# A change to a kernel

A Trainium2 kernel in raw Bass. Each change is traced through the code before it is run; then its result is given, and at the end why.

## The inputs

From the reference program:

~~~python
kernel_name = 'mk_decoder_preln_d2_seqx_r8_5e5c4a'
~~~

The reference program's inputs, by name, type and shape:

~~~text
x: float32 [4, 256, 256]
ctx_512: float32 [4, 256, 64]
L0_attn_q_w: float32 [2048, 256]
L0_attn_q_b: float32 [2048]
L0_attn_k_w: float32 [2048, 256]
L0_attn_k_b: float32 [2048]
L0_attn_v_w: float32 [2048, 256]
L0_attn_v_b: float32 [2048]
L0_attn_a_w: float32 [16, 256]
L0_attn_a_b: float32 [16]
L0_attn_b_w: float32 [16, 256]
L0_attn_b_b: float32 [16]
L0_attn_og_w: float32 [2048, 256]
L0_attn_o_w: float32 [256, 2048]
L0_attn_o_b: float32 [256]
L0_xattn_W_k: float32 [64, 64]
L0_xattn_b_k: float32 [64]
L0_xattn_ln_gamma: float32 [256]
L0_xattn_ln_beta: float32 [256]
L0_ffn_U: float32 [8, 256, 64]
L0_ffn_V: float32 [8, 64, 256]
L0_ffn_W1: float32 [256, 256]
L0_ffn_b1: float32 [256]
L0_ffn_W2: float32 [256, 8]
L0_ffn_b2: float32 [8]
L1_attn_Wqkv_w: float32 [768, 256]
L1_attn_Wqkv_b: float32 [768]
L1_attn_out_w: float32 [256, 256]
L1_attn_out_b: float32 [256]
L1_xattn_Wq: float32 [2048, 256]
L1_xattn_w_kc_q: float32 [16, 128, 192]
L1_xattn_w_kc_kv: float32 [16, 128, 64]
L1_xattn_W_qr: float32 [16, 192, 64]
L1_xattn_W_kr: float32 [16, 64, 64]
L1_xattn_Wo: float32 [256, 2048]
L1_ffn_w_gate: float32 [256, 8]
L1_ffn_w_gate_up: float32 [8, 256, 256]
L1_ffn_w_down: float32 [8, 128, 256]
L1_ffn_w_sh_gate_up: float32 [256, 1024]
L1_ffn_w_sh_down: float32 [512, 256]
~~~

## The kernel

This version passes the check below. Parts that the changes do not touch are left out, as marked.

~~~python
from contextlib import ExitStack, contextmanager
import concourse.bass as bass
from concourse import mybir
F32 = mybir.dt.float32
F32R = mybir.dt.float32r
ALU = mybir.AluOpType
ACT = mybir.ActivationFunctionType
AX_X = mybir.AxisListType.X
ds = bass.ds
P = 128
B, S, D = 4, 256, 256
T = B * S
NT = T // P
KT = D // P
TB = S // P
# ... lines 16 to 37 left out
def ln_before(s, b):
    return 2 * B + WOVEN.index((s, b)) if s in (2, 3) else B * s + b
# ... lines 40 to 123 left out
def decoder(nc, a, out, stages=6):
    ctx = ExitStack()
    with ctx:
# ... lines 127 to 130 left out
        bank = [ctx.enter_context(nc.psum_tensor(f"bank{n}", [P, 512], F32)) for n in range(8)]
        X = sb("X", [P, NT, D])
        HN = sb("HN", [P, NT, D])
        HT = sb("HT", [P, KT, T])
# ... lines 135 to 138 left out
        ln_var = sb("ln_var", [P, NT])
        ln_r = sb("ln_r", [P, NT])
        ln_t = sb("ln_t", [P, NT])
        ln_rstd = sb("ln_rstd", [P, NT])
        ln_none = sb("ln_none", [P, 1])
        half = sb("half", [P, 2 * NT])
        big = sb("big", [P, 16384])
        work = sb("work", [P, 9216])
        o_w = sb("o_w", [P, H0, D])
        b_w = sb("b_w", [P, KT, H0])
        bb_row = sb("bb_row", [P, H0])
        ob_row = sb("ob_row", [P, D])
        mask = sb("mask", [P, P])
        beta = sb("beta", [P, NT, H0])
        bt = work[:, 7 * T:7 * T + 6 * NT * H0].rearrange("p (n c) -> p n c", n=6)
        norm = sb("norm", [P, 4, 2 * NT])
        sumsq = sb("sumsq", [P, 2, 2, NT])
        outT = big[:, :].rearrange("p (h t) -> p h t", h=H0)
        qkT = work[:, 0:2 * T].rearrange("p (n t) -> p n t", n=2)
        qk_tok = work[:, 2 * T:3 * T].rearrange("p (t c) -> p t c", t=4)
        attn = work[:, 3 * T:4 * T].rearrange("p (t i) -> p t i", t=NT)
        v_tok = work[:, 4 * T:6 * T].rearrange("p (j t d) -> p j t d", j=2, t=NT)
        gate = work[:, 6 * T:8 * T].rearrange("p (j t d) -> p j t d", j=2, t=NT)
        tanh_g = work[:, 8 * T:8 * T + 256].rearrange("p (n d) -> p n d", n=2)
        qkv_b = work[:, 8 * T + 256:9 * T].rearrange("p (j c) -> p j c", j=2)
        gated = HN[:, 0:NT // 2, :].rearrange("p (t o) d -> p t o d", t=NT // 2).rearrange("p t o (u d) -> p (t o u) d", u=2)
        w_new = HN[:, NT // 2:NT, :].rearrange("p t d -> p (t d)")
        w_first = o_w[:, 0:KT * 4 * D0 // D, :].rearrange("p h d -> p (h d)")
        sq_out = sb("sq_out", [P, 2, D0])
        PJ = bank[0:3]
        TQ = bank[3][:, :].rearrange("p (n t) -> p n t", n=2)
        SC = [b[:, :].rearrange("p (t i) -> p t i", t=4) for b in bank[4:6]]
        OV = [b[:, :].rearrange("p (t d) -> p t d", t=4) for b in bank[6:8]]
        PRB = bank[6][:, 0:NT * H0]
        ctx_tok = work[:, 3 * T:3 * T + NT * XC].rearrange("p (t c) -> p t c", t=NT)
        ctxT = work[0:XC, 2 * T:3 * T]
        wk_T = sb("wk_T", [XC, XC])
        bk_col = sb("bk_col", [XC, 1])
        bk_row = sb("bk_row", [P, XC])
        kvT = sb("kvT", [XC, T])
        kv = sb("kv", [P, NT, XC])
        cos_k = work[:, 0:2 * XC].rearrange("p (t c) -> p t c", t=TB)
        sin_k = work[:, 2 * XC:4 * XC].rearrange("p (t c) -> p t c", t=TB)
        rot_k = work[:, 4 * XC:4 * XC + NT * XC].rearrange("p (t c) -> p t c", t=NT)
        lat2 = work[:, 5 * T:6 * T].rearrange("p (t c) -> p t c", t=NT)
        lat = sb("lat", [P, NT, XC])
        latT = sb("latT", [P, T])
        x_sim = work[:, 0:1024].rearrange("p (n t j) -> p n t j", n=2, t=TB)
        x_e = work[:, 1024:2048].rearrange("p (n t j) -> p n t j", n=2, t=TB)
        x_oT = work[0:XC, 2048:2560].rearrange("p (n i) -> p n i", n=2)
        x_stat = sb("x_stat", [P, TB, 6])
        x_mv = sb("x_mv", [P, TB, 2])
        x_v = sb("x_v", [P, 4, TB])
        x_nm = sb("x_nm", [P, 2, TB])
        x_sum = sb("x_sum", [P, 2, TB])
        x_rc = sb("x_rc", [P, TB])
        XO = bank[4]
        XS = bank[5][:, :].rearrange("p (t j) -> p t j", t=TB)
        f_b1 = sb("f_b1", [P, KT])
        f_w2 = sb("f_w2", [P, KT, FK])
        f_b2 = sb("f_b2", [P, FK])
        f_h = work[:, 2560:3072].rearrange("p (m t) -> p m t", m=KT)
        f_vx = work[:, 3072:4096].rearrange("p (m t) -> p m t", m=FM)
        f_ax = work[:, 4096:5120].rearrange("p (m t) -> p m t", m=FM)
        f_aT = work[0:FK, 5120:5376]
        f_al = sb("f_al", [P, 4, TB, FK])
        f_st = sb("f_st", [P, 3, TB])
        FH = bank[0][:, :].rearrange("p (m t) -> p m t", m=KT)
        FL = bank[1][:, 0:TB * FK].rearrange("p (t k) -> p t k", t=TB)
# ... lines 208 to 214 stand in the diff
        kc_kv = big[:, 8192:8192 + H2 * XC].rearrange("p (h c) -> p h c", h=H2)
        qr_T = big[0:R2, 9216:9216 + H2 * Q2].rearrange("p (h q) -> p h q", h=H2)
        kr_T = big[0:R2, 12288:12288 + H2 * XC].rearrange("p (h c) -> p h c", h=H2)
        a_b = sb("a_b", [P, 6])
        a_bs = sb("a_bs", [P, 6])
        a_par = sb("a_par", [P, 2])
        aob_row = sb("aob_row", [P, D])
        a_q = work[:, 0:512].rearrange("p (m t) -> p m t", m=KT)
        a_k = work[:, 512:1536].rearrange("p (o m t) -> p o m t", o=2, m=KT)
        a_qn = big[:, 8192:8704].rearrange("p (m t) -> p m t", m=KT)
        a_kn = big[:, 8704:9728].rearrange("p (o m t) -> p o m t", o=2, m=KT)
        a_vT = work[:, 1536:2048].rearrange("p (m t) -> p m t", m=KT)
        a_v = work[:, 2048:2048 + TB * H1 * P].rearrange("p (l h c) -> p l h c", l=TB, h=H1)
        a_vd = [work[:, 2048 + n * HM * P:2048 + n * HM * P + HM * (P + D1)].rearrange("p (h c) -> p h c", h=HM)[:, :, 0:D1]
                for n in range(TB * KT)]
        a_p = work[:, 6272:7808].rearrange("p (n t s) -> p n t s", n=3, t=TB)
        a_cT = HN[:, TB:2 * TB, :]
        a_pT = HN[:, 2 * TB:4 * TB, :].rearrange("p (n l) t -> p n l t", n=2)
        a_nm = sb("a_nm", [P, 3, TB])
        a_sum = sb("a_sum", [P, 3, TB])
        a_rc = sb("a_rc", [P, 3, TB])
        AS = [b[:, :].rearrange("p (t s) -> p t s", t=TB) for b in (bank[2], bank[3], bank[0])]
        AT = [b[:, :].rearrange("p (l t) -> p l t", l=TB) for b in bank[4:6]]
        AC = bank[6:8]
        AB = bank[1][:, :].rearrange("p (m t) -> p m t", m=KT)
        l_q = work[:, 0:1024]
        l_rot = work[0:QH, 1024:3072].rearrange("p (o t) -> p o t", o=2)
        l_pr = work[0:QH, 3072:5120].rearrange("p (n t) -> p n t", n=4)
        l_p = work[:, 6144:7168].rearrange("p (n t l) -> p n t l", n=2, t=TB)
        l_pT = work[:, 7680:8192].rearrange("p (l t) -> p l t", l=TB)
        l_cT = big[:, 8192:16384].rearrange("p (m t) -> p m t", m=H2 // 2)
        g_now = work[0:QH, 8192:8192 + 8 * XC].rearrange("p (o j n c) -> p o j n c", o=2, j=2, n=2)
        l_nm = sb("l_nm", [P, 2, TB])
        l_sum = sb("l_sum", [P, 2, TB])
        l_rc = sb("l_rc", [P, 2, TB])
        LR = bank[2:4]
        LU = bank[4]
        LS = bank[5][:, :].rearrange("p (t l) -> p t l", t=TB)
        LT = bank[6][:, :].rearrange("p (l t) -> p l t", l=TB)
        LC = bank[7][:, :].rearrange("p (n t) -> p n t", n=2)
        e_gate = sb("e_gate", [P, KT, E6])
        e_rev = sb("e_rev", [P, E6])
        e_gu = big[:, 0:4096].rearrange("p (k e f) -> p k e f", k=KT, e=E6)
        e_sgu = big[:, 4096:6144].rearrange("p (k f) -> p k f", k=KT)
        e_dn = big[:, 6144:8192].rearrange("p (e d) -> p e d", e=E6)
        e_r = work[:, 4096:4096 + 6 * NT * E6].rearrange("p (n t e) -> p n t e", n=6, t=NT)
        e_s = sb("e_s", [P, 6, NT])
        e_comb = sb("e_comb", [P, NT, E6])
        e_th = work[:, 2048:2560].rearrange("p (n t) -> p n t", n=2)
        e_sg = work[:, 2560:3072].rearrange("p (n t) -> p n t", n=2)
        e_act = work[:, 3072:3584].rearrange("p (n t) -> p n t", n=2)
        EG = [b[:, :].rearrange("p (g t) -> p g t", g=2) for b in bank[0:2]]
        EY = [b[:, :].rearrange("p (t d) -> p t d", t=TB) for b in bank[2:4]]
        ES = bank[4:6]
        EL = bank[6][:, 0:NT * E6].rearrange("p (t e) -> p t e", t=NT)
        def passing(stack, name, shape, dt=F32):
            return stack.enter_context(nc.sbuf_tensor(name, shape, dt))
        with ExitStack() as early:
            H_hi, H_lo = passing(early, "H_hi", [P, KT, T], F32R), passing(early, "H_lo", [P, KT, T], F32R)
            W_hi, W_lo = [passing(early, n, [P, 2, KT, 4 * D0], F32R) for n in ("W_hi", "W_lo")]
        w5 = sb("w5", [P, 2, KT * K2 + Q2])
        e_sdn = sb("e_sdn", [P, SF, D])
        cos_q = sb("cos_q", [QH, 2, S])
        sin_q = sb("sin_q", [QH, 2, S])
        Gw = sb("Gw", [QH, 2, H2, XC])
        with ExitStack() as mid:
            f_wvu = passing(mid, "f_wvu", [P, 2048])
            gam_row = passing(mid, "gam_row", [P, S])
            bet_row = passing(mid, "bet_row", [P, S])
# ... lines 284 to 316 left out
        ln_tr = sem("ln_tr")
        ln_ht = sem("ln_ht")
# ... lines 319 to 357 left out
        xo_ok = sem("xo_ok")
# ... lines 359 to 365 left out
        fh_ok = sem("fh_ok")
# ... lines 367 to 377 left out
        fo_read = sem("fo_read")
# ... lines 379 to 437 left out
        def _(sp):
# ... lines 439 to 490 left out
            for b in range(B):
                if stages < 6:
                    sp.wait_ge({1: o_read, 2: ln_h, 3: fo_read, 4: ao_read, 5: lf_read}[stages], {1: NT, 2: 2 * B + B, 3: B, 4: B, 5: NT}[stages])
# ... lines 494 to 498 left out
        def _(pool):
# ... lines 500 to 502 left out
            def ln_power(s, b, place=None):
                at = TB * b if place is None else place
                pool.wait_ge(ln_ve, ln_before(s, b) + 1)
# ... lines 506 to 536 left out
            if stages >= 3:
# ... lines 538 to 548 left out
                pool.wait_ge(fo_read, B)
# ... lines 550 to 612 left out
        def _(v):
# ... lines 614 to 626 left out
            def ln_apply(s, b, place=None):
                at = TB * b if place is None else place
                two = slice(at, at + TB)
                v.wait_ge(ln_pw, ln_before(s, b) + 1)
# ... lines 631 to 745 left out
                mask_scores(H0 - 1, n)
            for n in range(2):
                gate_out(H0 - 1, 1, n, True)
            def similarity(b):
                n = b % 2
                v.wait_ge(xs_mm, b + 1)
                if b >= 2:
                    v.wait_ge(xs_exp, b - 1)
                for t in range(TB):
                    ins = nc.vector.bn_stats(x_stat[:, t, :], XS[:, t, :])
                link(ins)
                for t in range(TB):
                    ins = nc.vector.bn_aggr(x_mv[:, t, :], x_stat[:, t, :])
                link(ins)
                nc.vector.tensor_scalar(x_v[:, 0, :], x_mv[:, :, 1], X0_EPS, None, ALU.add).then_inc(xs_ve, 1)
                for t in range(TB):
                    ins = nc.vector.scalar_tensor_tensor(out=x_sim[:, n, t, :], in0=XS[:, t, :],
                                                         scalar=x_mv[:, t, 0:1], in1=gam_row[:, :],
                                                         op0=ALU.subtract, op1=ALU.mult)
                ins.then_inc(xs_free, 1)
                v.wait_ge(xs_pw, b + 1)
                link(nc.vector.scalar_tensor_tensor(out=x_v[:, 2, :], in0=x_v[:, 1, :], scalar=-0.5, in1=x_v[:, 1, :],
                                                    op0=ALU.mult, op1=ALU.mult))
                link(nc.vector.tensor_tensor(x_v[:, 2, :], x_v[:, 2, :], x_v[:, 0, :], ALU.mult))
                link(nc.vector.scalar_tensor_tensor(out=x_v[:, 3, :], in0=x_v[:, 2, :], scalar=1.5, in1=x_v[:, 1, :],
                                                    op0=ALU.add, op1=ALU.mult))
                for t in range(TB):
                    ins = nc.vector.scalar_tensor_tensor(out=x_sim[:, n, t, :], in0=x_sim[:, n, t, :],
                                                         scalar=x_v[:, 3, t:t + 1], in1=bet_row[:, :],
                                                         op0=ALU.mult, op1=ALU.add)
                link(ins)
                nc.vector.tensor_reduce(x_nm[:, n, :], x_sim[:, n], AX_X, ALU.max, negate=True).then_inc(xs_nm, 1)
            def attend_context(b):
                n = b % 2
                v.wait_ge(xs_exp, b + 1)
                link(nc.vector.reciprocal(x_rc[:, :], x_sum[:, n, :]))
                for t in range(TB):
                    ins = nc.vector.scalar_tensor_tensor(out=X[:, TB * b + t, :], in0=x_e[:, n, t, :],
                                                         scalar=x_rc[:, t:t + 1], in1=X[:, TB * b + t, :],
                                                         op0=ALU.mult, op1=ALU.add)
                link(ins)
            def mixture(b):
                wide = [P, TB, FK]
                lg, ex, al = f_al[:, 0], f_al[:, 1], f_al[:, 2]
                v.wait_ge(fl_mm, b + 1)
                link(nc.vector.tensor_tensor(lg, FL, f_b2[:, :].unsqueeze(1).broadcast_to(wide), ALU.add))
                link(nc.vector.tensor_reduce(f_st[:, 0, :], lg, AX_X, ALU.max))
                nc.vector.tensor_tensor(lg, lg, f_st[:, 0, :].unsqueeze(2).broadcast_to(wide), ALU.subtract).then_inc(fl_ex, 1)
                v.wait_ge(fl_e, b + 1)
                link(nc.vector.tensor_reduce(f_st[:, 1, :], ex, AX_X, ALU.add))
                link(nc.vector.reciprocal(f_st[:, 2, :], f_st[:, 1, :]))
                nc.vector.tensor_tensor(al, ex, f_st[:, 2, :].unsqueeze(2).broadcast_to(wide), ALU.mult).then_inc(fl_al, 1)
            def weigh(b):
                for n in range(2):
                    v.wait_ge(fa_mm, 2 * b + n + 1)
                    v.wait_ge(fx_ok, 2 * b + n + 1)
                    nc.vector.tensor_tensor(f_ax[:, 2 * n:2 * n + 2, :], f_vx[:, 2 * n:2 * n + 2, :], FA[n],
                                            ALU.mult).then_inc(fa_ok, 1)
                v.wait_ge(fo_mm, b + 1)
                nc.vector.tensor_tensor(X[:, TB * b:TB * b + TB, :], X[:, TB * b:TB * b + TB, :], FO, ALU.add).then_inc(fo_read, 1)
                v.wait_ge(fo_read, b + 1)
            v.wait_ge(x_bias, 1)
            v.wait_ge(ld_2, 32)
            for t in range(NT):
                v.wait_ge(o_mm, t + 1)
                nc.vector.tensor_tensor(X[:, t, :], X[:, t, :], bank[t % 2][:, 0:D], ALU.add).then_inc(o_read, 1)
                if t % TB == TB - 1:
                    v.wait_ge(o_read, t + 1)
                    ln_rows(1, t // TB)
                    if t // TB >= 2:
# ... lines 816 to 828 stand in the diff
                v.wait_ge(av_tr, b + 1)
                if after:
                    v.wait_ge(ac_mm, KT * b)
                for n in range(TB * KT):
                    ins = nc.vector.tensor_copy(a_vd[n], bank[1][:, n * P:n * P + P].rearrange("p (h c) -> p h c", h=HM))
                ins.then_inc(av_ok, 1)
            def next_keys(b):
                v.wait_ge(a_ok, 3 * b + 2)
                nc.vector.tensor_copy(a_k, a_kn).then_inc(a_now, 1)
            def heads(b, between, more):
                for n in range(H1 + 2):
                    if n < H1:
                        v.wait_ge(as_mm, H1 * b + n + 1)
                        nc.vector.tensor_reduce(a_nm[:, n % 3, :], AS[n % 3], AX_X, ALU.max, negate=True).then_inc(as_nm, 1)
                    if n == 0:
                        value_rows(b, between)
                    if 1 <= n <= H1:
                        v.wait_ge(as_exp, H1 * b + n)
                        nc.vector.reciprocal(a_rc[:, (n - 1) % 3, :], a_sum[:, (n - 1) % 3, :]).then_inc(as_rc, 1)
                    if n == H1 - 1 and more:
                        next_keys(b + 1)
                    if n >= 2 and n % 2:
                        v.wait_ge(at_mm, H1 * b + n - 1)
                        nc.vector.tensor_copy(a_pT[:, 1], AT[1]).then_inc(at_od, 1)
                    if n == LN_AT and between:
                        attend_self(b - 1)
                    if n == LN_AT + 1 and between:
                        ln_stats(4, b - 1, 0)
                    if n == LN_AT + 2 and between:
                        ln_apply(4, b - 1, 0)
            def attend_self(b):
                v.wait_ge(ao_mm, b + 1)
                xb = X[:, ds(TB * b, TB), :]
                link(nc.vector.tensor_tensor(xb, xb, AB, ALU.add))
                v.sem_inc(ao_read, 1)
            if stages >= 4:
                v.wait_ge(ld_4, 16 * 7)
                nc.vector.tensor_scalar(a_bs[:, 0:2], a_b[:, 0:2], D1 ** -0.5, None, ALU.mult)
                nc.vector.tensor_scalar(a_bs[:, 2:4], a_b[:, 2:4], a_par[:, 0:1], None, ALU.mult)
                nc.vector.tensor_scalar(a_bs[:, 4:6], a_b[:, 2:4], a_par[:, 1:2], None, ALU.mult).then_inc(consts, 1)
                v.wait_ge(x_bias, 2)
                next_keys(0)
                heads(0, False, True)
                with nc.vector.Fori(1, B - 1) as b, link.over(b, 1, B - 1, 6):
                    heads(b, True, True)
                heads(B - 1, True, False)
                attend_self(B - 1)
                ln_rows(4, B - 1, 0)
            def rotate(r, part, after):
                if part == 0:
                    v.wait_ge(lb_mm, r + 1)
                    if after:
                        v.wait_ge(lb_add, r)
                products = ((0, cos_q[:, 0]), (1, sin_q[:, 0]), (1, cos_q[:, 1]), (0, sin_q[:, 1]))
                for n in (2 * part, 2 * part + 1):
                    src, table = products[n]
                    ins = nc.vector.tensor_tensor(l_pr[:, n, :].rearrange("p (b s) -> p b s", b=2),
                                                  LR[src][0:QH, :].rearrange("p (b s) -> p b s", b=2),
                                                  table.unsqueeze(1).broadcast_to([QH, 2, S]), ALU.mult)
                ins.then_inc(lb_rot, 1)
            def row_max(u, n):
                v.wait_ge(ls_mm, u + 1)
                nc.vector.tensor_reduce(l_nm[:, n % 2, :], LS, AX_X, ALU.max, negate=True).then_inc(ls_nm, 1)
            def query_lo(p, r):
                j, c = r // 2, r % 2
                upper, cols = slice(XC, 2 * XC), slice(512 * c, 512 * c + 512)
                v.wait_ge(lu_hi, 4 * p + r + 1)
                nc.vector.tensor_tensor(l_u[upper, j, cols], LU[upper, :], l_u[upper, j, cols].bitcast(F32),
                                        ALU.subtract).then_inc(lu_ok, 1)
# ... lines 898 to 997 left out
        def _(act):
            def ln_columns(s, b, src):
                act.wait_ge(ln_tr, ln_before(s, b) + 1)
                nc.scalar.copy(HT[:, :, ds(S * b, S)], src[:, :].rearrange("p (k t) -> p k t", k=KT)).then_inc(ln_ht, 1)
# ... lines 1002 to 1006 left out
            for b in range(B):
# ... lines 1008 to 1015 left out
                ln_columns(0, b, bank[6 + b % 2])
                act.wait_ge(ln_ht, b + 1)
# ... lines 1018 to 1040 left out
                                         scale=0.5).then_inc(tanh_done, 1)
                    if t:
                        squares(h, j, t - 1, after)
                    if t in (3, 5, 7):
                        columns(h, (t - 3) // 2)
                    if after and t == 0:
                        columns(h - 1, 3)
                    if more and t == 1:
                        weights_hi(h + 1, 1 - j, after)
                    if after > 1 and t == 4:
                        head_out(h - 2)
                squares(h, j, NT - 1, after)
            head_columns(0, 0, 0, True)
            for n in range(2):
                act.wait_ge(lat_mm, n + 1)
                nc.scalar.copy(latT[:, 512 * n:512 * n + 512], bank[4 + n][:, :]).then_inc(latT_ok, 1)
            z, m, u, w, lw, c = [bt[:, n, :] for n in range(6)]
            act.wait_ge(bt_abs, 1)
            nc.scalar.activation(u, c, ACT.Exp, scale=-1.0).then_inc(bt_exp, 1)
            act.wait_ge(bt_w, 1)
            nc.scalar.activation(lw, w, ACT.Ln).then_inc(bt_ln, 1)
            head_columns(1, 1, 1, True)
            with nc.scalar.Fori(1, H0 // 2 - 1) as i:
                for j in range(2):
                    head_columns(2 * i + j, j, 2, True)
            head_columns(H0 - 2, 0, 2, True)
            head_columns(H0 - 1, 1, 2, False)
            columns(H0 - 1, 3)
            head_out(H0 - 2)
            head_out(H0 - 1)
            def context_out(b):
                act.wait_ge(xo_mm, b + 1)
                nc.scalar.activation(x_oT[:, b % 2, :], XO[0:XC, 0:S], ACT.Copy, scale=X0_SCALE).then_inc(xo_ok, 1)
            def context_exp(b):
                n = b % 2
                act.wait_ge(xs_nm, b + 1)
                for t in range(TB):
                    ins = nc.scalar.activation(x_e[:, n, t, :], x_sim[:, n, t, :], ACT.Exp, bias=x_nm[:, n, t:t + 1],
                                               accum_out=x_sum[:, n, t:t + 1])
                ins.then_inc(xs_exp, 1)
            def hidden(b):
                act.wait_ge(fh_mm, b + 1)
                for m in range(KT):
                    ins = nc.scalar.activation(f_h[:, m, :], FH[:, m, :], ACT.Relu, bias=f_b1[:, m:m + 1])
                ins.then_inc(fh_ok, 1)
                for n in range(2):
                    act.wait_ge(fx_mm, 2 * b + n + 1)
                    nc.scalar.copy(f_vx[:, 2 * n:2 * n + 2, :], FX[n]).then_inc(fx_ok, 1)
            def mixture_exp(b):
                act.wait_ge(fl_ex, b + 1)
                nc.scalar.activation(f_al[:, 1], f_al[:, 0], ACT.Exp).then_inc(fl_e, 1)
                act.wait_ge(fa_tr, b + 1)
                nc.scalar.copy(f_aT, FT).then_inc(fa_T, 1)
            def keep_G(n):
                act.wait_ge(wp_mm, 2 * n + 1)
                nc.scalar.copy(Gw[:, n // 2, 8 * (n % 2):8 * (n % 2) + 8, :], WP[0:QH, :].rearrange("p (h c) -> p h c", h=8)).then_inc(wp_ok, 1)
            def keep_M(n):
                act.wait_ge(wp_mm, 2 * n + 2)
                nc.scalar.copy(Mw[:, 2 * n:2 * n + 2, :], WP[:, :].rearrange("p (m d) -> p m d", m=2)).then_inc(wp_ok, 1)
            for b in range(B):
                ln_columns(1, b, bank[6 + b % 2])
                if b in (1, 2):
                    context_out(b - 1)
                if b >= 2:
                    context_exp(b - 2)
            for n in range(1, B + 2):
                if n + 1 < B:
                    context_out(n + 1)
                if n >= 2:
# ... lines 1110 to 1124 stand in the diff
                if kind == 0:
                    if after:
                        act.wait_ge(a_now, 2 * b)
                    for m in range(KT):
                        ins = nc.scalar.activation(a_qn[:, m, :], AB[:, m, :], ACT.Identity, bias=a_bs[:, m:m + 1],
                                                   scale=D1 ** -0.5)
                elif kind == 1:
                    for o in range(2):
                        for m in range(KT):
                            ins = nc.scalar.activation(a_kn[:, o, m, :], AB[:, m, :], ACT.Identity,
                                                       bias=a_bs[:, 2 + 2 * o + m:3 + 2 * o + m], scale=a_par[:, o:o + 1])
                else:
                    for m in range(KT):
                        ins = nc.scalar.activation(a_vT[:, m, :], AB[:, m, :], ACT.Identity, bias=a_b[:, 4 + m:5 + m])
                ins.then_inc(a_ok, 1)
            def next_queries(b):
                act.wait_ge(a_ok, 3 * b + 1)
                nc.scalar.copy(a_q, a_qn).then_inc(a_now, 1)
            def context_columns(b, m):
                act.wait_ge(ac_mm, KT * b + m + 1)
                nc.scalar.copy(a_cT[:, m, :], AC[m][:, 0:S]).then_inc(ac_T, 1)
            def head_exps(b, between, more):
                for n in range(H1 + 2):
                    if n == 0 and between:
                        context_columns(b - 1, 1)
                    if more and n in NEXT_AT[0:3]:
                        next_columns(b + 1, NEXT_AT.index(n), True)
                    if n < H1:
                        act.wait_ge(as_nm, H1 * b + n + 1)
                        for t in range(TB):
                            ins = nc.scalar.activation(a_p[:, n % 3, t, :], AS[n % 3][:, t, :], ACT.Exp,
                                                       bias=a_nm[:, n % 3, t:t + 1], accum_out=a_sum[:, n % 3, t:t + 1])
                        ins.then_inc(as_exp, 1)
                    if n == H1 - 1 and more:
                        next_queries(b + 1)
                    if n >= 2 and n % 2 == 0:
                        act.wait_ge(at_mm, H1 * b + n - 1)
                        nc.scalar.copy(a_pT[:, 0], AT[0]).then_inc(at_ev, 1)
                    if n == HM + 3:
                        context_columns(b, 0)
                    if n == LN_AT + 3 and between:
                        ln_columns(4, b - 1, bank[1])
            if stages >= 4:
                act.wait_ge(consts, 3)
                for kind in range(3):
                    next_columns(0, kind, False)
                next_queries(0)
                head_exps(0, False, True)
                with nc.scalar.Fori(1, B - 1) as b:
                    head_exps(b, True, True)
                head_exps(B - 1, True, False)
                context_columns(B - 1, 1)
                ln_columns(4, B - 1, bank[1])
            def query_keys(p, q, c):
                act.wait_ge(l_q_mm, 4 * p + q + 1)
                nc.scalar.copy(l_q[:, 512 * c:512 * c + 512], bank[c][:, :]).then_inc(l_q_ok, 1)
            def query_latents(p, r, use):
                j, c = r // 2, r % 2
                act.wait_ge(lu_mm, 4 * p + r + 1)
                if use:
                    act.wait_ge(ls_mm, 8 * p - 8 + 2 * (2 * c + 1) + j + 1)
                nc.scalar.copy(l_u[:, j, 512 * c:512 * c + 512], LU[:, :]).then_inc(lu_hi, 1)
            def attended(p, u, n):
                b = n // 2
                act.wait_ge(lv_mm, u + 1)
                nc.scalar.copy(l_cT[:, ds(p - 1, 1), b * S:b * S + S].rearrange("p o t -> p (o t)"), LC[:, b % 2, :]).then_inc(lc_ok, 1)
            def unit_exp(u, n):
                act.wait_ge(ls_nm, u + 1)
                for t in range(TB):
# ... lines 1194 to 1216 left out
            if stages >= 5:
# ... lines 1218 to 1226 left out
                for b in range(B):
                    ln_columns(5, b, bank[6 + b % 2])
                    act.wait_ge(ln_ht, 5 * B + b + 1)
# ... lines 1230 to 1251 left out
        def _(pe):
            mm = nc.tensor.matmul
            def ln_turn(s, b, dst, place=None, behind=1):
                if s or b >= 2:
                    pe.wait_ge(ln_ht, ln_before(s, b) - behind)
                pe.wait_ge(ln_h, ln_before(s, b) + 1)
                for t in range(TB):
                    for k in range(KT):
                        ins = nc.tensor.transpose(dst[:, k * S + t * P:k * S + t * P + P],
                                                  HN[:, (TB * b if place is None else place) + t, k * P:k * P + P],
                                                  ident[:, :])
                ins.then_inc(ln_tr, 1)
            pe.wait_ge(ld_c, 16)
            for b in range(B):
                ln_turn(0, b, bank[6 + b % 2])
# ... lines 1267 to 1275 left out
            pe.wait_ge(ln_ht, B)
# ... lines 1277 to 1322 left out
            def head(h, j, after):
                for t in range(NT):
                    project_tile(h, j, t, after)
                    if after:
                        if t == 0:
                            turn_queries(h - 1, 3, after)
                        if t == 1:
                            scores(h - 1, after > 1)
                        if t in (5, 6):
                            values(h - 1, 1 - j, t - 5, after > 1)
                        if t in (2, 3) and after > 1:
                            turn_head(h - 2, t - 2)
                    if t in (2, 4, 6):
                        turn_queries(h, t // 2 - 1, after)
            pe.wait_ge(consts, 1)
            head(0, 0, 0)
            pe.wait_ge(lat_ok, 1)
            for t in range(NT):
                ins = nc.tensor.transpose(bank[4 + t // 4][:, t % 4 * P:t % 4 * P + P], lat2[:, t, :], ident[:, :])
                if t % 4 == 3:
                    ins.then_inc(lat_mm, 1)
            pe.wait_ge(ld_1, 16 * 4)
            for t in range(NT):
                for k in range(KT):
                    ins = mm(PRB[:, t * H0:t * H0 + H0], HT[:, k, t * P:t * P + P], b_w[:, k, :],
                             start=(k == 0), stop=(k == KT - 1))
            ins.then_inc(bt_mm, 1)
            head(1, 1, 1)
            with nc.tensor.Fori(1, H0 // 2) as i:
                for j in range(2):
                    head(2 * i + j, j, 2)
            turn_queries(H0 - 1, 3, True)
            scores(H0 - 1, True)
            for n in range(2):
                turn_head(H0 - 2, n)
            for n in range(2):
                values(H0 - 1, 1, n, True)
            for n in range(2):
                turn_head(H0 - 1, n)
            def context_product(b):
                pe.wait_ge(ln_ht, B + b + 1)
                if b:
                    pe.wait_ge(xo_ok, b)
                for k in range(KT):
                    ins = mm(XO[0:XC, 0:S], kv[:, TB * b + k, :], HT[:, k, b * S:b * S + S],
                             start=(k == 0), stop=(k == KT - 1))
                ins.then_inc(xo_mm, 1)
            def context_similarity(b):
                pe.wait_ge(xo_ok, b + 1)
                if b:
                    pe.wait_ge(xs_free, b)
                for t in range(TB):
                    ins = mm(XS[:, t, :], x_oT[:, b % 2, t * P:t * P + P], kvT[:, b * S:b * S + S],
                             start=True, stop=True)
                ins.then_inc(xs_mm, 1)
            pe.wait_ge(pj_read, NT * H0)
            pe.wait_ge(ld_o, 16)
            pe.wait_ge(outT_ok, 2 * H0)
            for t in range(NT):
                if t >= 2:
                    pe.wait_ge(o_read, t - 1)
                for h in range(H0):
                    ins = mm(bank[t % 2][:, 0:D], outT[:, h, t * P:t * P + P], o_w[:, h, :],
                             start=(h == 0), stop=(h == H0 - 1))
                ins.then_inc(o_mm, 1)
                if t % TB == 0 and t:
                    ln_turn(1, t // TB - 1, bank[6 + (t // TB - 1) % 2])
                    if t // TB >= 2:
                        context_product(t // TB - 2)
# ... lines 1392 to 1399 stand in the diff
                                 start=(k == 0), stop=(k == KT - 1))
                ins.then_inc(fh_mm, 1)
            def ffn_ranks(b, n):
                if b:
                    pe.wait_ge(fa_ok, 2 * b - 1 + n)
                for m in range(2):
                    for k in range(KT):
                        ins = mm(FX[n][:, m, :], f_v[:, k, (2 * n + m) * P:(2 * n + m + 1) * P], HT[:, k, b * S:b * S + S],
                                 start=(k == 0), stop=(k == KT - 1))
                ins.then_inc(fx_mm, 1)
            def ffn_logits(b):
                pe.wait_ge(fh_ok, b + 1)
                if b:
                    pe.wait_ge(fa_T, b)
                for t in range(TB):
                    for k in range(KT):
                        ins = mm(FL[:, t, :], f_h[:, k, t * P:t * P + P], f_w2[:, k, :], start=(k == 0), stop=(k == KT - 1))
                ins.then_inc(fl_mm, 1)
            def ffn_alpha(b):
                pe.wait_ge(fl_al, b + 1)
                for t in range(TB):
                    ins = nc.tensor.transpose(FT[:, t * P:t * P + P], f_al[:, 2, t, :], ident[:, :])
                ins.then_inc(fa_tr, 1)
            def ffn_spread(b):
                pe.wait_ge(fa_T, b + 1)
                pe.wait_ge(fx_ok, 2 * b + 2)
                for m in range(FM):
                    ins = mm(FA[m // 2][:, m % 2, :], f_sel[:, m, :], f_aT, start=True, stop=True)
                    if m % 2:
# ... lines 1429 to 1434 stand in the diff
                ins.then_inc(fo_mm, 1)
            def product_G(n):
                if n:
                    pe.wait_ge(wp_ok, 2 * n)
                for h in range(8 * (n % 2), 8 * (n % 2) + 8):
                    ins = mm(WP[0:QH, (h % 8) * XC:(h % 8 + 1) * XC], qr_T[:, h, n // 2 * QH:n // 2 * QH + QH], kr_T[:, h, :],
                             start=True, stop=True)
                ins.then_inc(wp_mm, 1)
            def product_M(n):
                pe.wait_ge(wp_ok, 2 * n + 1)
                for m in range(2 * n, 2 * n + 2):
                    for j in range(2):
                        ins = mm(WP[j * XC:j * XC + XC, (m % 2) * D:(m % 2) * D + D], kc_kv[:, 2 * m + j, :], wo_T[:, 2 * m + j, :],
                                 start=True, stop=True)
                ins.then_inc(wp_mm, 1)
            pe.wait_ge(ln_ht, 2 * B)
            pe.wait_ge(o_read, NT)
            pe.wait_ge(ld_3, 16 * 7)
            for n in range(1, B + 2):
                b = n - 2
                if n + 1 < B:
                    context_product(n + 1)
                    context_similarity(n + 1)
                if b >= 0:
                    ffn_hidden(b)
                    ffn_ranks(b, 0)
                    ffn_logits(b)
# ... lines 1462 to 1469 stand in the diff
                    pe.wait_ge(ld_p, 16 * 4)
                if n <= B:
                    product_G(n - 1)
# ... lines 1473 to 1478 stand in the diff
            ln_turn(3, B - 1, bank[7], behind=0)
            def project(b, kind):
                if kind:
                    pe.wait_ge(a_ok, 3 * b + kind)
                if kind < 3:
                    for m in range(KT):
                        for k in range(KT):
                            ins = mm(AB[:, m, :], a_w[:, k, kind * D + m * P:kind * D + m * P + P], HT[:, k, ds(b * S, S)],
                                     start=(k == 0), stop=(k == KT - 1))
                    ins.then_inc(a_mm, 1)
                else:
                    for t in range(TB):
                        for m in range(KT):
                            ins = nc.tensor.transpose(bank[1][:, t * D + m * P:t * D + m * P + P], a_vT[:, m, t * P:t * P + P], ident[:, :])
                    ins.then_inc(av_tr, 1)
            def attend(b, between, more):
                pe.wait_ge(a_now, 2 * b + 2)
                for n in range(H1 + 3):
                    if more and n in NEXT_AT:
                        if n == NEXT_AT[0]:
                            pe.wait_ge(av_ok, b + 1)
                            pe.wait_ge(ln_ht, 4 * B + b)
                        project(b + 1, NEXT_AT.index(n))
                    if n < H1:
                        m, g, o = n // 8, n % 8 // 2, n % 2
                        rows = slice(32 * g, 32 * g + 32)
                        if n >= 3:
                            pe.wait_ge(as_exp, H1 * b + n - 2)
                        for t in range(TB):
                            ins = mm(AS[n % 3][:, t, :], a_q[rows, m, t * P:t * P + P], a_k[rows, o, m, :], start=True, stop=True)
                        ins.then_inc(as_mm, 1)
                    if between and n == 2:
                        pe.wait_ge(av_ok, b + 1)
                        project_out(b - 1)
                    if 2 <= n < H1 + 2:
                        q = n - 2
                        pe.wait_ge(ap_ok, H1 * b + q + 1)
                        if q >= 2:
                            (pe.wait_ge(at_ev, H1 // 2 * b + q // 2) if q % 2 == 0 else pe.wait_ge(at_od, H1 // 2 * b + q // 2))
                        for l in range(TB):
                            for t in range(TB):
                                ins = nc.tensor.transpose(AT[q % 2][:, l, t * P:t * P + P], a_p[:, q % 3, t, l * P:l * P + P], ident[:, :])
                        ins.then_inc(at_mm, 1)
                    if n >= 3:
                        q = n - 3
                        (pe.wait_ge(at_ev, H1 // 2 * b + q // 2 + 1) if q % 2 == 0 else pe.wait_ge(at_od, H1 // 2 * b + q // 2 + 1))
                        if q == 0:
                            pe.wait_ge(av_ok, b + 1)
                        for l in range(TB):
                            ins = mm(AC[q // HM][:, 0:S], a_v[:, l, q, :], a_pT[:, q % 2, l, :],
                                     start=(q % HM == 0 and l == 0), stop=(q % HM == HM - 1 and l == TB - 1))
                        if q % HM == HM - 1:
                            ins.then_inc(ac_mm, 1)
                    if n == LN_AT + 3 and between:
                        pe.wait_ge(ao_read, b)
                        ln_turn(4, b - 1, bank[1], 0, 0)
            def project_out(b):
                pe.wait_ge(ac_T, KT * b + KT)
                for t in range(TB):
                    for c in range(KT):
                        ins = mm(AB[:, t, :], a_cT[:, c, t * P:t * P + P], a_ow[:, c, :], start=(c == 0), stop=(c == KT - 1))
                ins.then_inc(ao_mm, 1)
            if stages >= 4:
                pe.wait_ge(wp_ok, 8)
                pe.wait_ge(ld_4, 16 * 7)
                pe.wait_ge(consts, 3)
                for kind in range(4):
                    project(0, kind)
                attend(0, False, True)
# ... lines 1548 to 1552 left out
                ln_turn(4, B - 1, bank[1], 0, 0)
# ... lines 1554 to 1645 left out
            if stages >= 5:
                pe.wait_ge(ln_ht, 5 * B)
# ... lines 1648 to 1655 left out
                for t in range(NT):
# ... lines 1657 to 1661 left out
                    if t >= 3 and t % 2:
                        b = t // 2 - 1
                        ln_turn(5, b, bank[6 + b % 2])
                expert_up(0, 0, False)
                expert_up(0, 1, False)
                ln_turn(5, 3, bank[7])
# ... lines 1668 to 1690 left out
            if stages >= 6:
                pe.wait_ge(ln_ht, 6 * B)
# ... lines 1693 to 1716 left out
~~~

## The check

Each version is built for the chip and then run in the instruction-level simulator with its race detector on. The run must end, and the outputs must be finite and agree with the reference within bounds. A version can fail by a data race, a semaphore race, a deadlock, NaN or inf, wrong values, a read of memory that it has not written, or a refusal by the build. The simulator fills memory that was never written with NaN and refuses most reads of bytes that still belong to an earlier tile.

## Change 1, to the kernel above

~~~diff
--- before.py
+++ after.py
@@ -208,7 +208,7 @@
         FT = bank[1][0:FK, 0:S]
         FA = [b[:, :].rearrange("p (m t) -> p m t", m=2) for b in bank[2:4]]
         FX = FA
-        FO = bank[0][:, :].rearrange("p (t d) -> p t d", t=TB)
+        FO = bank[4][:, :].rearrange("p (t d) -> p t d", t=TB)
         wo_T = o_w[:, :, :]
         Mw = o_w[:, 0:H2 // 2, :]
         WP = bank[6]
@@ -816,13 +816,14 @@
                         similarity(t // TB - 2)
             v.wait_ge(ld_3, 16 * 7)
             for n in range(1, B + 2):
+                if n >= 2:
+                    mixture(n - 2)
                 if n <= B:
                     attend_context(n - 1)
                     ln_rows(2, n - 1)
                 if n + 1 < B:
                     similarity(n + 1)
                 if n >= 2:
-                    mixture(n - 2)
                     weigh(n - 2)
                     ln_rows(3, n - 2)
             def value_rows(b, after):
@@ -1110,15 +1111,14 @@
                     hidden(n - 2)
                 if n >= 3:
                     ln_columns(3, n - 3, bank[7])
-                if n <= B:
-                    ln_columns(2, n - 1, bank[7])
-                if n + 1 < B:
-                    context_exp(n + 1)
                 if n >= 2:
                     mixture_exp(n - 2)
                 if n <= B:
                     keep_G(n - 1)
+                    ln_columns(2, n - 1, bank[7])
                     keep_M(n - 1)
+                if n + 1 < B:
+                    context_exp(n + 1)
             ln_columns(3, B - 1, bank[7])
             def next_columns(b, kind, after):
                 act.wait_ge(a_mm, 3 * b + kind + 1)
@@ -1392,8 +1392,9 @@
                         context_similarity(t // TB - 2)
             ln_turn(1, B - 1, bank[7])
             def ffn_hidden(b):
+                pe.wait_ge(ln_ht, ln_before(2, b) + 1)
                 if b:
-                    pe.wait_ge(fo_read, b)
+                    pe.wait_ge(fh_ok, b)
                 for m in range(KT):
                     for k in range(KT):
                         ins = mm(FH[:, m, :], f_w1[:, k, m * P:m * P + P], HT[:, k, b * S:b * S + S],
@@ -1429,6 +1430,10 @@
                         ins.then_inc(fa_mm, 1)
             def ffn_out(b):
                 pe.wait_ge(fa_ok, 2 * b + 2)
+                if b:
+                    pe.wait_ge(fo_read, b)
+                else:
+                    pe.wait_ge(xo_ok, B)
                 for t in range(TB):
                     for m in range(FM):
                         ins = mm(FO[:, t, :], f_ax[:, m, t * P:t * P + P], f_u[:, m, :], start=(m == 0), stop=(m == FM - 1))
@@ -1462,8 +1467,6 @@
                     ffn_ranks(b, 1)
                 if b >= 1:
                     ln_turn(3, b - 1, bank[7], behind=0)
-                if n <= B:
-                    ln_turn(2, n - 1, bank[7], behind=0)
                 if b >= 0:
                     ffn_alpha(b)
                 if n == 1:
@@ -1473,6 +1476,7 @@
                 if b >= 0:
                     ffn_spread(b)
                 if n <= B:
+                    ln_turn(2, n - 1, bank[7], behind=0)
                     product_M(n - 1)
                 if b >= 0:
                     ffn_out(b)
~~~

### Trace

1. The diff, in order:
   - FO moves from bank 0 to bank 4, which XO also uses.
   - Vector: mixture(n-2) moves ahead of attend_context(n-1), ln_rows(2,n-1) and similarity(n+1).
   - Scalar: ln_columns(2,n-1) moves between keep_G and keep_M; context_exp(n+1) moves to the end of the trip.
   - PE: ffn_hidden gains a wait on ln_ht and swaps its fo_read wait for fh_ok.
   - PE: ffn_out gains fo_read >= b, or xo_ok >= B when b is 0.
   - PE: ln_turn(2,n-1) moves behind ffn_spread, ahead of product_M.

2. FO in bank 4. Is XO still live? context_product(n+1) runs only while n+1 < 4, so product(3) at n=2 is the last. ffn_out(0), also n=2, waits `xo_ok, B` = 4, the count reached when context_out(3) has read XO. For b=1..3, `fo_read, b` proves that weigh(b-1) has read FO. The view is one whole 2 KiB bank; the t=0 group finishes before t=1 starts, and the start flag clears bits, not data. The next user, AT, follows ln_turn(3,3), whose ln_h wait needs ln_rows(3,3), after weigh(3) and its own fo_read wait. Closed.

3. Bank 0 now holds FH alone. ffn_hidden(b) needs hidden(b-1) to have read it, and `fh_ok, b` says that. What else did the removed fo_read cover? FX banks 2 and 3: ffn_ranks waits fa_ok 2b-1+n. f_vx: the same wait puts weigh's read before the next fx_mm. FL/FT in bank 1: ffn_logits waits fa_T >= b. f_h: the next fh_mm follows logits(b-1), and the Trainium skill's TensorE page says matmuls complete in program order. f_ax: weigh(b-1) waited for fo_mm before weigh(b) writes. None is left open.

4. ln_ht counts. WOVEN is left out; the order on Vector gives (2,0),(2,1),(3,0),(2,2),(3,1),(2,3),(3,2),(3,3), counts 9 to 16. PE turns: n=1 (2,0); n=2 (2,1); n=3 (3,0),(2,2); n=4 (3,1),(2,3); n=5 (3,2); then (3,3). Scalar copies in that order too. ffn_hidden waits 9, 10, 12, 14, each copied one trip earlier. HT[b] is therefore the s=2 result. It is overwritten by (3,b) only after ranks(b,1) and the turn.

5. Trip n=1 for a cycle. PE: product(2), similarity(2), product_G(0), turn(2,0), product_M(0). Vector: attend(0) on xs_exp 1, issued before the loop, then ln_rows(2,0) and similarity(2). Scalar: context_out(2), keep_G(0) on wp_mm 1, columns(2,0), keep_M(0) on wp_mm 2, context_exp(2) on xs_nm 3. Each wait meets an earlier producer.

6. Trip n=2. Vector opens with mixture(0), needing fl_mm 1. PE gets there through xo_ok 4 (Scalar's context_out(3)), xs_free 3 (similarity(2), trip 1), ln_ht 9 and fh_ok 1. Scalar's hidden(0) increments fh_ok before waiting for fx_mm, so logits proceeds. mixture_exp(0) answers fl_ex; alpha(0) and fa_T follow. Could turn(2,1) block? It needs ln_h 10 from Vector's ln_rows(2,1), behind attend(1), and xs_exp 2 is already there. context_exp(3) at trip end needs similarity(3), which waits for xs_mm 4 and xs_exp 2. ffn_out(0) waits for weigh(0), later on Vector. No cycle.

7. Trip n=3: attend(2) needs xs_exp 3, given in trip 1; turn(3,0) needs ln_h 11 from the end of trip 2, then columns(3,0) lets Scalar reach mixture_exp(1). n=4 needs xs_exp 4, given in trip 2. n=5: ffn_hidden(3) waits 14, from trip 4; turn(3,3) then waits 15. These end.

8. Reordered buffers. mixture(b) rewrites f_al[2], read by alpha(b-1); fl_mm b+1 follows alpha(b-1) on PE. context_exp(b) rewrites x_e slot b%2 after xs_nm b+1, which follows attend(b-2) and its link. HN[b]: ln_rows(3,b) follows fo_mm b+1, issued after the moved turn(2,b). f_aT: fa_tr b+1 follows spread(b-1).

9. Banks 6 and 7. product_G waits wp_ok 2n and product_M 2n+1; turns with behind=0 wait for every prior copy. Pool's order is left out, but the relative order of Vector's LN and similarity steps, which feed it, is unchanged. DMA gates after the FFN are unseen as well; the printed `fo_read, B` is Pool's wait.

10. The riskiest access is ffn_out(0) writing bank 4, closed by `pe.wait_ge(xo_ok, B)`; no fault was found, so a pass is forecast.

Verdict before the run: it passes the check (chance of passing: 88 in 100).

### Result

The version passed the check.

## Why change 1 passed

A near version failed with a data race:

~~~text
RaceCondition: Single-core race (core 0)
READ(HT) without proper synchronization with prior op WRITE(HT) which is Activation instruction #535, but this READ is only synchronized with Activation instructions through #534.
Prior Instruction I-3315 : ACT TensorCopy wait:S[ln_tr]>=10 out=[dt.float32@HT_set+256:[[2048, 128], [1024, 2], [1, 256]]] in=[dt.float32@bank7_set:[[512, 128], [1, 512]]]  update:S[ln_ht]++1
[cut]
~~~

From that version to this one:

~~~diff
--- before.py
+++ after.py
@@ -1393,4 +1393,5 @@
             ln_turn(1, B - 1, bank[7])
             def ffn_hidden(b):
+                pe.wait_ge(ln_ht, ln_before(2, b) + 1)
                 if b:
                     pe.wait_ge(fh_ok, b)
~~~

The easiest place to break is `ffn_hidden(b)` reading `HT[:, k, b * S:b * S + S]`, which Scalar's `ln_columns(2, b, bank[7])` writes one trip earlier.

Before the change, that copy stood ahead of `keep_G(n - 1)` on Scalar. The wait `pe.wait_ge(wp_ok, 2 * n + 1)` in `product_M` therefore also covered it. The change puts the copy after `keep_G`, so that wait no longer reaches it. `fh_ok` >= b proves only `hidden(b - 1)`, which is earlier still.

The new `pe.wait_ge(ln_ht, ln_before(2, b) + 1)` names the copy itself, with counts 9, 10, 12 and 14 for b = 0 to 3.

The near version differs by this line alone. Its message names a write with `wait:S[ln_tr]>=10` at `HT_set+256`, which is the copy for (2,1). The unnamed reader is likely `ffn_hidden(1)`. "Only synchronized ... through #534" fits a PE that has seen `keep_G(1)`, the instruction likely just before the copy, and nothing later.

For b = 0, `context_similarity(3)` already waits for `xo_ok` 4, whose increment Scalar issues after the (2,0) copy. This fits a report that starts at b = 1. The deciding rule, that a cross-engine read needs a wait reaching its writer, comes from the message.

On a chip. No chip run of this version is shown, and a pass in the simulator leaves that open.

The trace in hindsight. Step 4 decided it: it recounts `ln_ht` as 9, 10, 12 and 14 and finds each copy one trip earlier. It does not say that `product_M`'s `wp_ok` wait used to cover the copy, nor that moving the copy behind `keep_G` made the new wait necessary. Step 10 ranks the bank 4 write as riskiest, while the near run shows the `HT` read was the exposed one. 

Step 4 inferred the left-out `WOVEN` from Vector's order; the printed `ln_tr` >= 10 at offset 256 agrees for (2,1). Step 9 rested on left-out Pool lines and DMA gates; the pass settles these for the simulator only.

To carry over. When a copy is moved past another increment on its engine, list the readers that relied on that increment to cover the copy, and check that each now has a wait that reaches the copy, such as one on the copy's own semaphore with the right count.
